# A change to a kernel

A Trainium2 kernel in raw Bass. Each change is traced through the code before it is run; then its result is given, and at the end why.

## The inputs

The reference program's inputs, by name, type and shape:

~~~text
x: float32 [6250, 128]
src: int32 [206250]
dst: int32 [206250]
edge_attr_128: float32 [206250, 128]
L0_gnn_w_self: float32 [128, 128]
L0_gnn_b_self: float32 [128]
L0_gnn_w_neigh: float32 [128, 128]
L0_gnn_b_neigh: float32 [128]
L1_gnn_u: float32 [64, 64]
L1_gnn_W1: float32 [256, 256]
L1_gnn_b1: float32 [256]
L1_gnn_W2: float32 [256, 256]
L1_gnn_b2: float32 [256]
L1_gnn_W3: float32 [448, 256]
L1_gnn_b3: float32 [256]
L1_gnn_W4: float32 [256, 128]
L1_gnn_b4: float32 [128]
L2_gnn_We: float32 [128, 128]
L2_gnn_be: float32 [128]
L2_gnn_W1: float32 [256, 128]
L2_gnn_b1: float32 [128]
L2_gnn_W2: float32 [128, 128]
L2_gnn_b2: float32 [128]
L3_gnn_W: float32 [128, 128]
L3_gnn_att_src: float32 [1, 4, 32]
L3_gnn_att_dst: float32 [1, 4, 32]
L3_gnn_bias: float32 [128]
L3_gnn_gamma: float32 [128]
L3_gnn_beta: float32 [128]
~~~

## The kernel

This version passes the check below. Parts that the changes do not touch are left out, as marked.

~~~python
from collections import namedtuple
from contextlib import ExitStack
import numpy as np
import concourse.bass as bass
from concourse import mybir
F32 = mybir.dt.float32
I32 = mybir.dt.int32
FR = mybir.dt.float32r
BF = mybir.dt.bfloat16
ALU = mybir.AluOpType
ACT = mybir.ActivationFunctionType
AX = mybir.AxisListType
P = 128
G = 4
BIG = 3.0e38
HROW = 132
HB = 136
# ... lines 18 to 23 stand in the diff
def plan(n_nodes, n_edges, n_rand):
    nb = -(-n_nodes // P)
    nt = -(-n_edges // (P * G)) * G
    lo, hi = [], []
    for b in range(nb):
        ends = []
# ... lines 30 to 33 left out
        lo.append(max(0, int(ends[0] // P)))
        hi.append(min(nt, int(-(-ends[1] // P))))
    lo[0], hi[-1] = 0, nt
# ... lines 37 to 47 stand in the diff
    at, begun = {}, {}
    for p in sorted(opens):
        for b in opens[p]:
            begun[b] = max(p, begun.get(b - 1, -far) + near, begun.get(b - 2, -far) + far)
            for k, o in enumerate(offs):
                at.setdefault(begun[b] + o, []).append((b, k))
    return at
class Serial:
    def __init__(self, tick, own, idle):
        self.tick, self.own, self.idle = tick, own, idle
        self.at, self.gone, self.steps = 16, 0, 0
    def on(self, e):
        e.wait_ge(self.tick, self.at)
        self.at, self.steps = self.at + 16, self.steps + 1
# ... lines 62 to 66 left out
    def loop(self, nc, n, steps, gathers, body):
        at, gone, before = self.at, self.gone, self.steps
# ... lines 69 to 71 left out
        assert self.steps == before + steps
        self.at, self.gone, self.steps = at + 16 * n * steps, gone + 16 * n * gathers, before + n * steps
def build(nc, n_nodes, n_edges, n_rand, a, out):
# ... lines 75 to 80 stand in the diff
    NR1 = 9
# ... lines 82 to 86 left out
    ND = 5
# ... lines 88 to 100 stand in the diff
    SLO = [min(s for s in range(NS) if B0[s] <= b <= B1[s]) for b in range(NB)]
    SHI = [max(s for s in range(NS) if B0[s] <= b <= B1[s]) for b in range(NB)]
# ... lines 103 to 108 stand in the diff
            return c.enter_context(nc.sbuf_tensor(name, shape, dt))
        def sem(name):
            return ctx.enter_context(nc.semaphore(name))
        def where(p):
# ... lines 113 to 118 stand in the diff
        ytab = nc.dram_tensor("ytab", [NBP, 128], F32)
        htab = nc.dram_tensor("htab", [NBP, HROW], F32)
        xg = nc.dram_tensor("xg", [NBP, 128], F32)
# ... lines 122 to 128 stand in the diff
        xs = sb("xs", [P, NB, P])
# ... lines 130 to 132 left out
        iob = sb("iob", [P, P], BF)
        ioc = sb("ioc", [P, S * NB], BF)
# ... lines 135 to 140 stand in the diff
        par = sb("par", [P, 3])
        ident = sb("ident", [P, P])
        onesb = sb("onesb", [P, P], BF)
# ... lines 144 to 165 left out
        indr = sb("indr", [P, P], BF)
        st = sb("st", [P, 6])
# ... lines 168 to 173 stand in the diff
        held = sb("held", [P, ND, 384])
# ... lines 175 to 181 stand in the diff
        bank = [ctx.enter_context(nc.psum_tensor(f"bank{i}", [P, 512], F32)) for i in range(8)]
        A, SUM = bank[0:2], bank[2:4]
# ... lines 184 to 191 left out
        s_src, s_idx, s_w, s_x = (sem(f"s_{n}") for n in ("src", "idx", "w", "x"))
        s_xhi, s_xlo = (sem(f"s_x{n}") for n in ("hi", "lo"))
        s_clear, s_third_v, s_third_a, s_b2w3 = (sem(f"s_{n}") for n in ("clear", "third_v", "third_a", "b2w3"))
        s_prep_v, s_prep_t, s_prep_a = (sem(f"s_prep_{n}") for n in "vta")
# ... lines 196 to 200 left out
        pre = ExitStack()
# ... lines 202 to 204 left out
        bup = sb("bup", [P, 7 * P], BF, c=pre)
        bmid = sb("bmid", [P, 7 * P], BF, c=pre)
        w3c = sb("w3c", [64, 256], c=pre)
# ... lines 208 to 225 stand in the diff
            (wA[:, 0, :], a["L0_selfT"]), (wA[:, 1, :], a["L0_neighT"]),
# ... lines 227 to 249 left out
        def prep_pool(e):
# ... lines 251 to 268 left out
            e.affine_select(out=mine[:, :], in_=mine[:, :], compare_op=ALU.is_ge, fill=0.0, base=S - 1,
                            pattern=[[S, GT]], channel_multiplier=-1).then_inc(s_const, 1)
# ... lines 271 to 276 left out
            s4 = sel[:, :, :].rearrange("q h (i j) -> q h i j", j=S)
# ... lines 278 to 283 stand in the diff
            e.dma_start(ends[:, :, :], a["dends"]).then_inc(s_idx, 16)
# ... lines 285 to 290 stand in the diff
                i = i.rearrange("(o n) -> o n", o=1) if len(i.shape) == 1 else i
# ... lines 292 to 332 stand in the diff
            e.wait_ge(s_mid, 1)
            e.tensor_copy(ioc[:, :], mid[:, :]).then_inc(s_mid, 1)
            e.tensor_copy(iob[:, :], iota[:, 0:P]).then_inc(s_mid, 1)
            e.wait_ge(s_x, 16)
            for c in range(NCB + 1):
# ... lines 338 to 344 left out
                if c:
# ... lines 346 to 348 left out
                    e.scalar_tensor_tensor(out=xhl[:, b, 0:128], in0=xs[:, b, :], scalar=SPLIT, in1=u, op0=ALU.mult,
                                           op1=ALU.subtract).then_inc(s_xhi, 1)
            e.wait_ge(s_w, W_ALL)
            e.tensor_tensor(bias[:, 0:128], bias[:, 0:128], bneigh[:, :], ALU.add).then_inc(s_third_v, 1)
            e.wait_ge(s_third_a, 1)
            e.tensor_tensor(brest, bias, bup[:, :], ALU.subtract).then_inc(s_third_v, 1)
            e.wait_ge(s_third_a, 2)
            e.wait_ge(s_clear, 1)
            e.wait_ge(s_third_v, 2)
            e.tensor_tensor(brow[64:65, :], brest[64:65, :], bmid[64:65, :], ALU.subtract).then_inc(s_third_v, 1)
# ... lines 359 to 365 stand in the diff
            e.tensor_copy(flagi[:, :], bank[0][0:1, 0:1]).then_inc(s_prep_v, 1)
        def prep_tensor(e):
# ... lines 368 to 370 left out
            e.matmul(BO[:, 0:256], cols[:, 1:2].broadcast_to([P, P]), w3[:, 2, :], start=False, stop=True).then_inc(s_b2w3, 1)
# ... lines 372 to 376 left out
            e.matmul(bank[3][:, 0:128], cols[:, 2:3].broadcast_to([P, P]), l2w1[:, 1, :], start=True,
                     stop=True).then_inc(s_prep_t, 1)
            for m in range(2):
# ... lines 380 to 386 stand in the diff
            e.activation(bias[:, 640:896], BO[:, 0:256], ACT.Copy).then_inc(s_prep_a, 1)
            e.wait_ge(s_prep_a, 1)
            e.wait_ge(s_third_v, 1)
            e.activation(bup[:, :], bias, ACT.Copy).then_inc(s_third_a, 1)
            e.wait_ge(s_third_v, 2)
            e.activation(bmid[:, :], brest, ACT.Copy).then_inc(s_third_a, 1)
            e.wait_ge(s_clear, 1)
            e.activation(brow[0:1, :], bias[0:1, :], ACT.Copy).then_inc(s_prep_a, 1)
            e.activation(brow[32:33, :], brest[32:33, :], ACT.Copy).then_inc(s_prep_a, 1)
# ... lines 396 to 411 left out
        def expected():
            s_eat = [sem(f"s_eat{i}") for i in range(NEA)]
            d0 = Dense(*(sem(f"s_{n}0") for n in Dense._fields))
            s_oh1, s_node1, s_sum1, s_kept1, s_add1, s_scaled1, s_sum3, s_kept3, s_add3 = (
                sem(f"s_{n}") for n in ("oh1", "node1", "sum1", "kept1", "add1", "scaled1", "sum3", "kept3", "add3"))
            s_ones0, s_mean0, s_turn0, s_turned0, s_lin0, s_norm0, s_root0, s_tx0, s_xT0, s_p0, s_pO0 = (
# ... lines 418 to 421 left out
            s_store0 = [sem(f"s_store0_{i}") for i in range(2)]
            s_part2 = [sem(f"s_part2_{i}") for i in range(NAT)]
            s_split2, s_full2v, s_full2a, s_sum2, s_low2, s_kept2, s_node2, s_add2, s_clear2 = (
                sem(f"s_{n}2") for n in ("split", "full_v", "full_a", "sum", "low", "kept", "node", "add", "clear"))
            s_in2, s_turn2, s_hid2, s_lin2, s_norm2, s_root2, s_tx2, s_xT2, s_h2, s_hout2 = (
# ... lines 427 to 432 left out
            held1 = sb("held1", [P, NK, 2, 384], FR, c=l1)
# ... lines 434 to 441 stand in the diff
            pk = sb("pk", [P, GT, 4], c=l3)
# ... lines 443 to 462 left out
            gathering.close()
# ... lines 464 to 471 stand in the diff
            rv1 = view(NR1, 384)
            hbf = hflat.bitcast(BF)
# ... lines 474 to 480 stand in the diff
            def landed3(s):
                return s_row3[s % NR3], 16 * sum(SIZE[w] for w in range(s % NR3, s + 1, NR3))
# ... lines 483 to 490 left out
            def slot_hots(e, s, s_oh, s_sum):
                if s >= 2:
                    e.wait_ge(s_sum, END[s - 2] + 1)
                e.tensor_tensor(slots_all(s), iota[:, 0:S].unsqueeze(1).broadcast_to([P, GT, S]),
                                slot[:, START[s]:START[s] + GT].unsqueeze(2).broadcast_to([P, GT, S]),
                                ALU.is_equal).then_inc(s_oh, 1)
            def node_hots(e, s, s_node, s_add, n, added):
                if s >= n:
# ... lines 499 to 518 stand in the diff
                for s in range(NS):
                    hots.setdefault(max(0, START[s] - GT // 2 + lag), []).append(s)
                nodes = {END[s] + lag + 8: s for s in range(NS)}
                keeps = {END[s] + lag + 9: s for s in range(NS)}
# ... lines 523 to 605 stand in the diff
                    e.wait_ge(d0.add, b + 1)
                    m = 6 * b
                    e.tensor_copy(d[:, 0:1], acc1(b, 129)[:, 128:129]).then_inc(s_mean0, 1)
                    e.wait_ge(s_mean0, m + 1)
                    e.tensor_scalar(d[:, 2:3], d[:, 0:1], 1.0, None, ALU.max).then_inc(s_mean0, 1)
                    e.tensor_scalar(d[:, 1:2], d[:, 0:1], 1.0, None, ALU.min).then_inc(s_mean0, 1)
                    e.tensor_scalar(d[:, 3:4], d[:, 0:1], 0.0, -BIG, ALU.is_equal, ALU.mult).then_inc(s_mean0, 1)
                    e.wait_ge(s_mean0, m + 2)
# ... lines 614 to 656 left out
            def tensor_post0(e, b, k):
# ... lines 658 to 672 left out
                elif k == 11:
                    e.wait_ge(s_xT0, b + 1)
# ... lines 675 to 693 stand in the diff
                    if (q - LOW0) % 2 == 0 and 0 <= c < NCB:
                        b = x_part(c)
                        e.tensor_tensor(xhl[:, b, 128:256], xs[:, b, :], xhl[:, b, 0:128].bitcast(F32), ALU.subtract).then_inc(
                            s_xlo, 1)
                    dense_hots(e, d0, q)
# ... lines 699 to 710 stand in the diff
                        scalar_post0(e, b, k)
            def tensor0(e):
                e.wait_ge(s_ones0, 1)
# ... lines 714 to 721 stand in the diff
            N1, HOTS1, NODES1, KEEPS1, ADDS1, W1 = places(
                LAG1, (0, 6, 11, 16, 21, 26, 31, 36, 37, 38, 39, 40, 45, 50, 55, 60), GT, 64)
            MLP = bank[0], bank[1], bank[4], bank[5]
            NM = len(MLP)
# ... lines 726 to 732 stand in the diff
                    for j in range(G):
                        gather(e, rv1[:, gi % NR1, j, 0:256], ptab[:, :], gi * G + j).then_inc(landed1(gi)[0], 16)
# ... lines 735 to 741 stand in the diff
# ... lines 742 to 848 left out
            def halves_to_nodes(e, b):
# ... lines 850 to 853 left out
                for s in range(SLO[b], SHI[b] + 1):
                    c = (b - B0[s]) * P
                    for h in range(2):
                        m = e.matmul(tail1(b)[:, 0:384], oh2[0:SL, s % ND, c:c + P], held1[0:SL, s % NK, h, :],
                                     start=s == SLO[b] and h == 0, stop=s == SHI[b] and h == 1)
                m.then_inc(s_add1, 1)
            def group1(gi, h=None):
# ... lines 861 to 867 stand in the diff
# ... lines 868 to 891 left out
            def tensor1(e):
                e.wait_ge(s_pO0, NB)
                told = 0
                for q in range(N1):
# ... lines 896 to 907 left out
                    if 0 <= t < NT:
                        s, i, _ = where(t)
# ... lines 910 to 918 left out
                        if t % G == G - 1 or t == END[s]:
                            w.then_inc(s_sum1, t + 1 - told)
# ... lines 921 to 953 stand in the diff
                y, hi, lo = hs[:, b, 0:128], yhl[:, b, 0:128], yhl[:, b, 128:256]
# ... lines 955 to 958 left out
                e.scalar_tensor_tensor(out=u, in0=y, scalar=SPLIT, in1=y, op0=ALU.mult, op1=ALU.subtract).then_inc(s_split2, 1)
                e.wait_ge(s_split2, 3 * c + 1)
                e.scalar_tensor_tensor(out=hi, in0=y, scalar=SPLIT, in1=u, op0=ALU.mult, op1=ALU.subtract).then_inc(s_split2, 1)
# ... lines 962 to 1022 left out
            def vector2(e):
                e.wait_ge(s_sum1, NT)
                e.wait_ge(s_add1, NB)
                for q in range(N2):
                    if q < NCB:
                        split2(e, q)
                    for u in FULL2.get(q, []):
                        if by_vector(u):
# ... lines 1031 to 1041 stand in the diff
                e.wait_ge(s_sum1, NT)
                e.wait_ge(s_add1, NB)
                for q in range(N2):
                    for u in FULL2.get(q, []):
                        if not by_vector(u):
                            e.activation(*part_ready(e, u), ACT.Copy).then_inc(s_full2a, 1)
# ... lines 1048 to 1063 stand in the diff
                        if h == 0 and g >= 2:
# ... lines 1065 to 1076 stand in the diff
            LAG3 = 4
# ... lines 1078 to 1188 left out
            def vector_post3(e, q, j):
                b, n = blocks3(q)
                o = V3 * q
                X, acc, m, r3 = hs[:, b:b + n, :], accs[:, q % 2, 0:n, :, :], mB[:, 0:n, :], rB[:, 0:n, :]
# ... lines 1193 to 1402 left out
        def any_order():
            V, S, T, GP, D = nc.vector, nc.scalar, nc.tensor, nc.gpsimd, nc.sync
# ... lines 1405 to 1582 left out
            def tiles(f, steps):
                def group(g):
# ... lines 1585 to 1587 left out
            def blocks(n_tiles, steps, body):
# ... lines 1589 to 1645 left out
def lay_out(inputs, n_nodes, n_edges, n_rand):
    nb, nt, lo, hi, first, last = plan(n_nodes, n_edges, n_rand)
# ... lines 1648 to 1653 left out
    src = np.zeros(ep, np.int32)
# ... lines 1655 to 1663 left out
    start, size, sb0, _ = groups(nt, first, last)
    head = np.ascontiguousarray(dst[1:-1].reshape(nt, P)[:, 0])
    out["dhead"] = head
# ... lines 1667 to 1678 stand in the diff
    ea = np.zeros((ep, 128), np.float32)
# ... lines 1680 to 1706 left out
~~~

## The check

Each version is built for the chip and then run in the instruction-level simulator with its race detector on. The run must end, and the outputs must be finite and agree with the reference within bounds. A version can fail by a data race, a semaphore race, a deadlock, NaN or inf, wrong values, a read of memory that it has not written, or a refusal by the build. The simulator fills memory that was never written with NaN and refuses most reads of bytes that still belong to an earlier tile. The race detector takes semaphore waits and drains, with what follows from them, as order. Queue order serves between TensorE's matmuls and transposes, except in the row-tile case below; on another engine it does not order a compute instruction's write after an earlier compute instruction's read, whatever the distance. It also counts as data races, when nothing orders them, two engines on one PSUM bank and 32-partition quadrant, reads included; two matmuls from different row tiles of one tiling mode into one bank and quadrant; and two Pool instructions in which different Q7 cores both read or both write the same 16 partitions, the cores being counted from each operand's start partition. A wait on an engine's compute instruction covers its earlier compute instructions. Most reads of SBUF or PSUM bytes last written under another tensor's name are refused, padding included.

## Change 1, to the kernel above

~~~diff
--- before.py
+++ after.py
@@ -18,6 +18,8 @@
 S = 6
 GT = P // S
 SL = S * GT
+W5 = S - 1
+GD = 31
 X2W = HROW + 5
 YW = 258
 Dense = namedtuple("Dense", "code hot adj count low sum kept node add clear")
@@ -37,11 +39,12 @@
     first = [min(b for b in range(nb) if lo[b] <= t < hi[b]) for t in range(nt)]
     last = [max(b for b in range(nb) if lo[b] <= t < hi[b]) for t in range(nt)]
     return nb, nt, lo, hi, first, last
-def groups(nt, first, last):
+def groups(nt, first, last, tiles=GT, blocks=2):
     start, t = [], 0
     while t < nt:
         start.append(t)
-        t = next((u for u in range(t + 1, min(t + GT, nt)) if last[u] - first[start[-1]] > 1), min(t + GT, nt))
+        t = next((u for u in range(t + 1, min(t + tiles, nt)) if last[u] - first[start[-1]] >= blocks),
+                 min(t + tiles, nt))
     size = [b - a for a, b in zip(start, start[1:] + [nt])]
     return start, size, [first[a] for a in start], [last[a + n - 1] for a, n in zip(start, size)]
 def tails(opens, offs, near, far):
@@ -75,6 +78,9 @@
     NB, NT, LO, HI, FIRST, LAST = plan(n_nodes, n_edges, n_rand)
     START, SIZE, B0, B1 = groups(NT, FIRST, LAST)
     NS = len(START)
+    DSTART, DSIZE, DB0, DB1 = groups(NT, FIRST, LAST, GD, 3)
+    DN = len(DSTART)
+    NDD = 3
     NG = NT // G
     NTP = -(-NT // P)
     NBP = NB * P
@@ -88,13 +94,14 @@
     NK = 4
     NU = 8
     CMID = S * NB // 2
+    BLANK = 1000.0
     CB = 6
     NCB = -(-NB // CB)
     THIRD = -(-NB // 3)
     PARTS = [min(THIRD, NB - THIRD * k) for k in range(3)]
     NAT = 4
     SPLIT = 4097.0
-    PIECE = next(n for n in range(2048, 0, -1) if NB * SL % n == 0)
+    PIECE = next(n for n in range(2048, 0, -1) if NB * P % n == 0)
     assert max(LAST[t] - FIRST[t] for t in range(NT)) <= 1 and max(B1[s] - B0[s] for s in range(NS)) <= 1
     END = [a + n - 1 for a, n in zip(START, SIZE)]
     GROUP = [s for s in range(NS) for _ in range(SIZE[s])]
@@ -103,6 +110,13 @@
     LASTS = {}
     for b in range(NB):
         LASTS.setdefault(SHI[b], []).append(b)
+    assert all(n == GD for n in DSIZE)
+    DEND = [a + n - 1 for a, n in zip(DSTART, DSIZE)]
+    DLO = [min(s for s in range(DN) if DB0[s] <= b <= DB1[s]) for b in range(NB)]
+    DHI = [max(s for s in range(DN) if DB0[s] <= b <= DB1[s]) for b in range(NB)]
+    DLASTS = {}
+    for b in range(NB):
+        DLASTS.setdefault(DHI[b], []).append(b)
     ctx = ExitStack()
     with ctx:
         def sb(name, shape, dt=F32, c=ctx):
@@ -113,6 +127,8 @@
             if p < NT:
                 return GROUP[p], p - START[GROUP[p]], SIZE[GROUP[p]]
             return NS + (p - NT) // GT, (p - NT) % GT, GT
+        def dense_where(p):
+            return p // GD, p % GD
         def wide(s):
             return (B1[s] - B0[s] + 1) * P
         ptab = nc.dram_tensor("ptab", [NBP, 256], F32)
@@ -122,7 +138,7 @@
         hg = nc.dram_tensor("hg", [NBP, HB], F32)
         ng = nc.dram_tensor("ng", [NBP, 4], F32)
         og = nc.dram_tensor("og", [NBP, 128], F32)
-        atab = nc.dram_tensor("atab", [NS * P, NB * SL], BF)
+        atab = nc.dram_tensor("atab", [DN * P, NB * P], BF)
         src = sb("src", [P, NT], I32)
         slot = sb("slot", [P, NS * GT])
         node = sb("node", [P, NS])
@@ -135,6 +151,8 @@
         iota = sb("iota", [P, 256])
         npcol = sb("npcol", [P, NB])
         oh2 = sb("oh2", [P, ND, 256], FR)
+        ohd = oh2[:, :, :].rearrange("p n c -> p (n c)")[:, 0:NDD * 3 * P].rearrange("p (n c) -> p n c", n=NDD)
+        ohdf = ohd.bitcast(F32)
         oh2f = oh2[:, :, :].bitcast(F32)
         sel = sb("sel", [G * GT, 4, SL])
         mine = sb("mine", [P, GT])
@@ -168,6 +186,7 @@
         mv = sb("mv", [P, 2])
         sd = sb("sd", [P, 2])
         small = sb("small", [P, 64])
+        dnode = small[:, 8:8 + DN]
         flag = sb("flag", [P, 8])
         flagi = sb("flagi", [1, 1], I32)
         gidx = sb("gidx", [P, 2], I32)
@@ -175,7 +194,7 @@
         gathering = ExitStack()
         halves0 = ExitStack()
         xhl = sb("xhl", [P, NB, YW], FR, c=halves0)
-        at0 = sb("at0", [P, 2, NB * SL], FR, c=halves0)
+        at0 = sb("at0", [P, 2, NB * P], FR, c=halves0)
         halves0.close()
         ring = sb("ring", [P, RING], c=gathering)
         oh = sb("oh", [P, 2, GT * (SL + S)], c=gathering)
@@ -208,18 +227,23 @@
         u0 = sb("u0", [64, 1], c=pre)
         l2e = sb("l2e", [P, P], c=pre)
         attb = sb("attb", [P, 2, P], c=pre)
-        ends = sb("ends", [P, 4, NTP], I32, c=pre)
-        span = sb("span", [P, 4, NTP], c=pre)
+        ends = sb("ends", [P, 8, NTP], I32, c=pre)
+        span = sb("span", [P, 8, NTP], c=pre)
         over0 = sb("over0", [P, 2, CB * P], c=pre)
         tmp = sb("tmp", [P, NT], c=pre)
         sbase = sb("sbase", [P, NS], I32, c=pre)
         dslot = sb("dslot", [P, NS], I32, c=pre)
+        dbase = sb("dbase", [P, 3, DN], I32, c=pre)
+        dout = sb("dout", [P, DN], c=pre)
         place = sb("place", [P, GT], c=pre)
         mid = sb("mid", [P, S * NB], c=pre)
         odd = sb("odd", [P, GT + GT % 2], c=pre)
         hflat = hs[:, :, :].rearrange("p a b -> p (a b)")
-        bias, brest = (hflat[:, 3 * NT + i * 7 * P:3 * NT + (i + 1) * 7 * P] for i in range(2))
-        d_cur, d_nxt, d_head = (hflat[:, i * NT:(i + 1) * NT].bitcast(I32) for i in range(3))
+        heldf = held[:, :, :].rearrange("p n c -> p (n c)")
+        bias, brest = (heldf[:, i * 7 * P:(i + 1) * 7 * P] for i in range(2))
+        d_head, d_cur, d_nxt = (hflat[:, i * NT:(i + 1) * NT].bitcast(I32) for i in range(3))
+        off0 = hflat[0:1, 2 * NT:3 * NT].bitcast(I32)
+        code0 = hflat[:, 3 * NT:4 * NT]
         def x_part(c):
             return slice(CB * c, min(CB * c + CB, NB))
         WEIGHTS = [
@@ -278,6 +302,7 @@
             e.affine_select(out=s4, in_=s4, compare_op=ALU.not_equal, fill=1.0, base=0,
                             pattern=[[-1, 4], [-4, GT], [0, S]], channel_multiplier=1).then_inc(s_const, 1)
             e.memset(brow[:, :], 0.0).then_inc(s_clear, 1)
+            e.memset(at0[:, 0, :].bitcast(F32), 0.0).then_inc(s_clear, 1)
         def prep_sync(e):
             e.dma_start(d_cur, a["dstT"]).then_inc(s_idx, 16)
             e.dma_start(d_head, a["dhead"].partition_broadcast(P)).then_inc(s_idx, 16)
@@ -285,6 +310,7 @@
             e.dma_start(d_nxt, a["nxtT"]).then_inc(s_idx, 16)
             e.dma_start(dslot[0:SL, :], a["dslots"]).then_inc(s_idx, 16)
             e.dma_start(sbase[:, :], a["gbase"].partition_broadcast(P)).then_inc(s_idx, 16)
+            e.dma_start(dbase[:, :, :], a["dgroups"].partition_broadcast(P)).then_inc(s_idx, 16)
             e.dma_start(xs[:, :, :], a["x_pad"].rearrange("(b p) f -> p b f", p=P)).then_inc(s_x, 16)
             e.dma_start(src[:, :], a["srcT"]).then_inc(s_src, 16)
             for o, i in WEIGHTS:
@@ -292,41 +318,60 @@
                 e.dma_start(o, i).then_inc(s_w, 16)
         def prep_vector(e):
             e.memset(slot[:, :], -1.0).then_inc(s_prep_v, 1)
-            e.wait_ge(s_idx, 96)
+            e.wait_ge(s_idx, 112)
             e.wait_ge(s_prep_v, 1)
             e.tensor_tensor(slot[:, 0:NT], d_cur, d_head, ALU.subtract).then_inc(s_prep_v, 1)
             e.tensor_tensor(span[:, 0, :], ends[:, 0, :], ends[:, 2, :], ALU.subtract).then_inc(s_prep_v, 1)
-            e.tensor_tensor(span[:, 3, :], ends[:, 1, :], ends[:, 2, :], ALU.subtract).then_inc(s_prep_v, 1)
-            e.tensor_tensor(span[:, 2, :], ends[:, 1, :], ends[:, 0, :], ALU.subtract).then_inc(s_prep_v, 1)
-            e.wait_ge(s_prep_v, 4)
-            e.tensor_tensor(span[:, 1, :], span[:, 3, :], ends[:, 3, :], ALU.subtract).then_inc(s_prep_v, 1)
-            e.wait_ge(s_prep_v, 6)
-            e.tensor_reduce(flag[:, 0:1], span[:, 0, :], AX.X, ALU.min).then_inc(s_prep_v, 1)
-            e.tensor_reduce(flag[:, 1:2], span[:, 1, :], AX.X, ALU.max).then_inc(s_prep_v, 1)
-            e.tensor_reduce(flag[:, 4:5], span[:, 2, :], AX.X, ALU.max).then_inc(s_prep_v, 1)
+            e.tensor_tensor(span[:, 5, :], ends[:, 1, :], ends[:, 2, :], ALU.subtract).then_inc(s_prep_v, 1)
+            e.tensor_tensor(span[:, 6, :], ends[:, 1, :], ends[:, 0, :], ALU.subtract).then_inc(s_prep_v, 1)
+            e.tensor_tensor(span[:, 3, :], ends[:, 4, :], ends[:, 0, :], ALU.subtract).then_inc(s_prep_v, 1)
+            e.scalar_tensor_tensor(out=span[:, 4, :], in0=ends[:, 0, :], scalar=float(S + W5 - 1 - P), in1=ends[:, 7, :],
+                                   op0=ALU.add, op1=ALU.subtract).then_inc(s_prep_v, 1)
+            e.wait_ge(s_prep_v, 7)
+            e.tensor_tensor(span[:, 7, :], span[:, 5, :], ends[:, 3, :], ALU.subtract).then_inc(s_prep_v, 1)
+            e.tensor_tensor(span[:, 2, :], span[:, 6, :], ends[:, 6, :], ALU.add).then_inc(s_prep_v, 1)
+            e.tensor_tensor(span[:, 1, :], span[:, 3, :], ends[:, 5, :], ALU.subtract).then_inc(s_prep_v, 1)
+            e.wait_ge(s_prep_v, 10)
+            e.tensor_reduce(flag[:, 0:1], span[:, 0:2, :], AX.XY, ALU.min).then_inc(s_prep_v, 1)
+            e.tensor_reduce(flag[:, 1:2], span[:, 7, :], AX.X, ALU.max).then_inc(s_prep_v, 1)
+            e.tensor_reduce(flag[:, 4:5], span[:, 2:5, :], AX.XY, ALU.max).then_inc(s_prep_v, 1)
             e.tensor_tensor(tmp[:, :], d_nxt, d_cur, ALU.subtract).then_inc(s_prep_v, 1)
-            e.wait_ge(s_prep_v, 10)
+            e.wait_ge(s_prep_v, 14)
             e.tensor_reduce(flag[:, 2:3], tmp[:, :], AX.X, ALU.min).then_inc(s_prep_v, 1)
-            e.wait_ge(s_prep_v, 11)
+            e.wait_ge(s_prep_v, 15)
             e.tensor_tensor(tmp[:, 0:NT - 1], d_cur[:, 1:NT], d_cur[:, 0:NT - 1], ALU.subtract).then_inc(s_prep_v, 1)
-            e.wait_ge(s_prep_v, 12)
+            e.wait_ge(s_prep_v, 16)
             e.tensor_reduce(flag[:, 3:4], tmp[:, 0:NT - 1], AX.X, ALU.min).then_inc(s_prep_v, 1)
-            e.wait_ge(s_prep_v, 13)
+            e.wait_ge(s_prep_v, 17)
             e.tensor_scalar(flag[:, 0:1], flag[:, 0:1], 0.0, None, ALU.is_lt).then_inc(s_prep_v, 1)
             e.tensor_scalar(flag[:, 1:2], flag[:, 1:2], 0.0, None, ALU.is_ge).then_inc(s_prep_v, 1)
             e.tensor_scalar(flag[:, 2:3], flag[:, 2:3], 0.0, None, ALU.is_lt).then_inc(s_prep_v, 1)
             e.tensor_scalar(flag[:, 3:4], flag[:, 3:4], 0.0, None, ALU.is_le).then_inc(s_prep_v, 1)
             e.tensor_scalar(flag[:, 4:5], flag[:, 4:5], float(S), None, ALU.is_ge).then_inc(s_prep_v, 1)
-            e.wait_ge(s_prep_v, 18)
+            e.wait_ge(s_prep_v, 22)
             e.tensor_reduce(flag[:, 5:6], flag[:, 0:5], AX.X, ALU.add).then_inc(s_prep_v, 1)
+            e.tensor_tensor(tmp[:, 0:NT - 1], d_cur[:, 0:NT - 1], d_head[:, 1:NT], ALU.is_equal).then_inc(s_prep_v, 1)
+            e.tensor_copy(code0[:, NT - 1:NT], slot[:, NT - 1:NT]).then_inc(s_prep_v, 1)
+            e.wait_ge(s_prep_v, 25)
+            e.scalar_tensor_tensor(out=code0[:, 0:NT - 1], in0=tmp[:, 0:NT - 1], scalar=float(W5), in1=slot[:, 0:NT - 1],
+                                   op0=ALU.mult, op1=ALU.max).then_inc(s_prep_v, 1)
+            heads0 = d_head[0:1, :].rearrange("p (s i) -> p s i", i=GD)
+            e.tensor_tensor(off0.rearrange("p (s i) -> p s i", i=GD), heads0, heads0[:, :, 0:1].broadcast_to([1, DN, GD]),
+                            ALU.subtract).then_inc(s_prep_v, 1)
             e.wait_ge(s_const, 12)
             e.tensor_tensor(place[:, :], place[:, :], mine[:, :], ALU.mult).then_inc(s_prep_v, 1)
             e.tensor_tensor(odd[:, 0:GT], odd[:, 0:GT], mine[:, :], ALU.mult).then_inc(s_prep_v, 1)
-            e.wait_ge(s_prep_v, 21)
+            e.tensor_scalar(dbase[:, 0, :], dbase[:, 0, :], npcol[:, 0:1], None, ALU.subtract).then_inc(s_prep_v, 1)
+            e.wait_ge(s_prep_v, 30)
             e.tensor_reduce(small[:, 0:1], place[:, :], AX.X, ALU.add).then_inc(s_prep_v, 1)
             e.tensor_reduce(par[:, 0:1], odd[:, 0:GT], AX.X, ALU.add).then_inc(s_prep_v, 1)
             e.tensor_tensor(node[0:SL, :], dslot[0:SL, :], sbase[0:SL, :], ALU.subtract).then_inc(s_prep_v, 1)
-            e.wait_ge(s_prep_v, 24)
+            e.tensor_tensor(dout[:, :], dbase[:, 0, :], dbase[:, 2, :], ALU.subtract).then_inc(s_prep_v, 1)
+            e.tensor_tensor(dnode, dbase[:, 0, :], dbase[:, 1, :], ALU.subtract).then_inc(s_prep_v, 1)
+            e.wait_ge(s_prep_v, 35)
+            e.tensor_scalar(dout[:, :], dout[:, :], float(W5), BLANK, ALU.is_ge, ALU.mult).then_inc(s_prep_v, 1)
+            e.wait_ge(s_prep_v, 36)
+            e.tensor_tensor(dnode, dnode, dout[:, :], ALU.add).then_inc(s_prep_v, 1)
             e.tensor_scalar(node[0:SL, :], node[0:SL, :], small[0:SL, 0:1], None, ALU.add).then_inc(s_prep_v, 1)
             e.tensor_scalar(par[:, 1:2], par[:, 0:1], -1.0, 1.0, ALU.mult, ALU.add).then_inc(s_prep_v, 1)
             e.tensor_copy(par[:, 2:3], par[:, 0:1]).then_inc(s_prep_v, 1)
@@ -359,7 +404,7 @@
             for s in range(2):
                 e.tensor_tensor(attb[:, s, :], attb[:, s, :], w3l[:, 0:128], ALU.mult).then_inc(s_prep_v, 1)
             for s in range(2):
-                e.wait_ge(s_prep_v, 28 + s)
+                e.wait_ge(s_prep_v, 41 + s)
                 e.tensor_reduce(w3l[:, 128 + 4 * s:132 + 4 * s], heads(attb[:, s, :]), AX.X, ALU.add).then_inc(
                     s_prep_v, 1)
             e.wait_ge(s_prep_t, 7)
@@ -380,7 +425,7 @@
                 e.matmul(bank[4][:, m:m + 1], w3c[:, m * P:(m + 1) * P], u0[:, :], start=True, stop=False)
                 e.matmul(bank[4][:, m:m + 1], b3r[0:1, m * P:(m + 1) * P], onec[0:1, 0:1], start=False,
                          stop=True).then_inc(s_prep_t, 1)
-            e.wait_ge(s_prep_v, 19)
+            e.wait_ge(s_prep_v, 23)
             e.matmul(bank[0][0:1, 0:1], flag[:, 5:6], onec[:, :], start=True, stop=True).then_inc(s_prep_t, 1)
         def prep_scalar(e):
             e.wait_ge(s_b2w3, 1)
@@ -434,8 +479,9 @@
             over1 = sb("over1", [P, 2, 384], c=l1)
             l1.close()
             o = NU * (P + 352) // 2
-            gint, low, code = (hflat[:, o + 2 * GT * i:o + 2 * GT * (i + 1)].rearrange("p (u c) -> p u c", u=2)
+            gint, low, code = (hflat[:, o + 2 * GD * i:o + 2 * GD * (i + 1)].rearrange("p (u c) -> p u c", u=2)
                                for i in range(3))
+            assert o + 6 * GD <= 2 * NT
             gint = gint.bitcast(I32)
             l3 = ExitStack()
             hots = sb("hots", [P, GT, S], c=l3)
@@ -464,8 +510,8 @@
             halves2 = ExitStack()
             yhl = sb("yhl", [P, NB, 256], FR, c=halves2)
             over = sb("over", [P, 2, CB * P], c=halves2)
-            adjb = sb("adjb", [P, NAT, THIRD * SL], BF, c=halves2)
-            adj = sb("adj", [P, 3, THIRD * SL], FR, c=halves2)
+            adjb = sb("adjb", [P, NAT, THIRD * P], BF, c=halves2)
+            adj = sb("adj", [P, 3, THIRD * P], FR, c=halves2)
             halves2.close()
             def view(n, w):
                 return ring[:, 0:n * G * w].rearrange("p (n g f) -> p n g f", n=n, g=G)
@@ -474,7 +520,7 @@
             hotU = hbf[:, 0:NU * P].rearrange("p (n c) -> p n c", n=NU)
             hotV = hbf[:, NU * P:NU * (P + 352)].rearrange("p (n c) -> p n c", n=NU)
             ADJ = bank[1], bank[4], bank[5]
-            AT = tuple(at0[:, i, :].rearrange("p (b c) -> p b c", c=SL) for i in range(2))
+            AT = tuple(at0[:, i, :].rearrange("p (b c) -> p b c", c=P) for i in range(2))
             rv3 = ring[:, 0:NR3 * GT * HROW].rearrange("p (t f) -> p t f", f=HROW)
             def landed1(gi):
                 return s_row[gi % NR1], 64 * (gi // NR1 + 1)
@@ -499,20 +545,29 @@
                     e.wait_ge(s_add, added)
                 e.tensor_scalar(oh2[0:SL, s % n, 0:wide(s)], iota[0:SL, 0:wide(s)], node[0:SL, s:s + 1], None,
                                 ALU.is_equal).then_inc(s_node, 1)
+            def dense_nodes(e, s, s_node, s_add):
+                if s >= NDD:
+                    e.wait_ge(s_add, DB1[s - NDD] + 1)
+                n = DB1[s] - DB0[s] + 1
+                m = e.tensor_scalar(ohd[:, s % NDD, 0:2 * P], iota[:, :], dnode[:, s:s + 1], None, ALU.is_equal)
+                if n > 2:
+                    m = e.tensor_scalar(ohd[:, s % NDD, 2 * P:3 * P], iota[:, 0:P], 2.0 * P, dnode[:, s:s + 1], ALU.add,
+                                        ALU.is_equal)
+                m.then_inc(s_node, 1)
             def acc1(b, w):
                 o = 0 if w > 256 else b % 2 * 256
                 return bank[0][:, o:o + w]
             def tail1(b):
                 return bank[6 + b % 2]
-            def add_nodes(e, b, w, c0, s_node, s_kept, per, s_read, reads, s_add):
-                e.wait_ge(s_node, SHI[b] + 1)
-                e.wait_ge(s_kept, per * (SHI[b] + 1))
+            def add_nodes(e, b, w, c0, s_node, s_kept, s_read, reads, s_add):
+                e.wait_ge(s_node, DHI[b] + 1)
+                e.wait_ge(s_kept, DHI[b] + 1)
                 if b:
                     e.wait_ge(s_read, reads * b)
-                for s in range(SLO[b], SHI[b] + 1):
-                    c = (b - B0[s]) * P
-                    m = e.matmul(acc1(b, w), oh2f[0:SL, s % ND, c:c + P], held[0:SL, s % ND, c0:c0 + w], start=s == SLO[b],
-                                 stop=s == SHI[b])
+                for s in range(DLO[b], DHI[b] + 1):
+                    c = (b - DB0[s]) * P
+                    m = e.matmul(acc1(b, w), ohdf[:, s % NDD, c:c + P], held[:, s % NDD, c0:c0 + w], start=s == DLO[b],
+                                 stop=s == DHI[b])
                 m.then_inc(s_add, 1)
             def places(lag, offs, near, far):
                 hots = {}
@@ -523,83 +578,100 @@
                 adds = {END[s] + lag + GT + 1: s for s in range(NS)}
                 at = tails({END[s] + lag + GT + 1: bs for s, bs in LASTS.items()}, offs, near, far)
                 return max(at) + 1, hots, nodes, keeps, adds, at
+            def dense_places(lag, offs, near, far):
+                nodes = {DEND[s] + lag + 8: s for s in range(DN)}
+                keeps = {DEND[s] + lag + 9: s for s in range(DN)}
+                adds = {DEND[s] + lag + GT + 1: s for s in range(DN)}
+                at = tails({DEND[s] + lag + GT + 1: bs for s, bs in DLASTS.items()}, offs, near, far)
+                return max(at) + 1, nodes, keeps, adds, at
             def codes(e, d, s):
-                n = SIZE[s]
-                c = slice(START[s], START[s] + n)
+                c = slice(DSTART[s], DSTART[s] + GD)
                 if s:
                     e.wait_ge(d.code, 5 * s)
-                e.tensor_scalar(gint[:, 0, 0:n], src[:, c], P - 1, None, ALU.bitwise_and).then_inc(d.code, 1)
-                e.tensor_scalar(gint[:, 1, 0:n], src[:, c], 7, None, ALU.arith_shift_right).then_inc(d.code, 1)
+                e.tensor_scalar(gint[:, 0, :], src[:, c], P - 1, None, ALU.bitwise_and).then_inc(d.code, 1)
+                e.tensor_scalar(gint[:, 1, :], src[:, c], 7, None, ALU.arith_shift_right).then_inc(d.code, 1)
                 if s >= 2:
-                    e.wait_ge(d.hot, 2 * (END[s - 2] + 1))
+                    e.wait_ge(d.hot, 2 * (DEND[s - 2] + 1))
                 e.wait_ge(d.code, 5 * s + 2)
-                e.tensor_copy(low[:, s % 2, 0:n], gint[:, 0, 0:n]).then_inc(d.code, 1)
-                e.scalar_tensor_tensor(out=code[:, s % 2, 0:n], in0=gint[:, 1, 0:n], scalar=float(S), in1=slot[:, c],
+                e.tensor_copy(low[:, s % 2, :], gint[:, 0, :]).then_inc(d.code, 1)
+                e.scalar_tensor_tensor(out=code[:, s % 2, :], in0=code0[:, c], scalar=float(NB), in1=gint[:, 1, :],
                                        op0=ALU.mult, op1=ALU.add).then_inc(d.code, 1)
                 e.wait_ge(d.code, 5 * s + 4)
-                e.tensor_scalar(code[:, s % 2, 0:n], code[:, s % 2, 0:n], -float(CMID), None, ALU.add).then_inc(d.code, 1)
+                e.tensor_scalar(code[:, s % 2, :], code[:, s % 2, :], -float(CMID), None, ALU.add).then_inc(d.code, 1)
             def dense_hots(e, d, q):
-                s, i, n = where(q)
+                s, i = dense_where(q)
                 if q == 0:
                     codes(e, d, 0)
-                if i == n // 2 and s + 1 < NS:
+                if i == GD // 2 and s + 1 < DN:
                     codes(e, d, s + 1)
                 if q < NT:
                     if i == 0:
                         e.wait_ge(d.code, 5 * s + 5)
                     if q >= NU:
-                        e.wait_ge(d.adj, q - NU + 1)
+                        e.wait_ge(d.adj, q - NU + 2)
                     e.tensor_scalar(hotU[:, q % NU, :], iob[:, :], low[:, s % 2, i:i + 1], None, ALU.is_equal).then_inc(
                         d.hot, 1)
                     e.tensor_scalar(hotV[:, q % NU, 0:S * NB], ioc[:, :], code[:, s % 2, i:i + 1], None,
                                     ALU.is_equal).then_inc(d.hot, 1)
-            def dense_counts(e, d, q):
+            def offsets(e, s):
+                return nc.values_load_multi_w_load_instructions(
+                    off0[0:1, DSTART[s]:DSTART[s] + GD], engines=[e.engine], min_val=0, max_val=P - W5,
+                    skip_runtime_bounds_check_because="the flag that chose this path bounds each offset in its group")[1]
+            def dense_counts(e, d, q, at):
                 if 1 <= q <= NT:
                     t = q - 1
-                    s, i, _ = where(t)
+                    s, i = dense_where(t)
+                    if i == 0:
+                        at[:] = offsets(e, s)
                     e.wait_ge(d.adj, t + 1)
+                    if i == 0 and s == 1:
+                        e.wait_ge(d.clear, 1)
                     if i == 0 and s >= 2:
                         e.wait_ge(d.sum, s - 1)
                         e.wait_ge(s_store0[s % 2], 16 * (s // 2))
-                    e.activation(AT[s % 2][:, :, S * i:S * i + S],
-                                 ADJ[t % 3][:, 0:S * NB].rearrange("p (b j) -> p b j", j=S), ACT.Copy).then_inc(d.count, 1)
+                    e.activation(AT[s % 2][:, :, bass.ds(at[i], W5)],
+                                 ADJ[t % 3][:, 0:W5 * NB].rearrange("p (j b) -> p b j", b=NB), ACT.Copy).then_inc(d.count, 1)
             def halves_kept(e, d, s):
                 e.wait_ge(d.sum, s + 1)
-                if s >= ND:
-                    e.wait_ge(d.add, B1[s - ND] + 1)
-                e.activation(held[0:SL, s % ND, 128:YW], SUM[s % 2][0:SL, 128:YW], ACT.Copy).then_inc(d.low, 1)
+                if s >= NDD:
+                    e.wait_ge(d.add, DB1[s - NDD] + 1)
+                e.activation(held[:, s % NDD, 128:YW], SUM[s % 2][:, 128:YW], ACT.Copy).then_inc(d.low, 1)
             def halves_added(e, d, s):
-                h = held[0:SL, s % ND, 128:256]
+                h = held[:, s % NDD, 128:256]
                 e.wait_ge(d.low, s + 1)
-                e.tensor_tensor(h, SUM[s % 2][0:SL, 0:128], h, ALU.add).then_inc(d.kept, 1)
+                e.tensor_tensor(h, SUM[s % 2][:, 0:128], h, ALU.add).then_inc(d.kept, 1)
             def dense_adjacency(e, d, q):
                 if q < NT:
                     e.wait_ge(d.hot, 2 * q + 2)
                     if q >= 3:
                         e.wait_ge(d.count, q - 2)
-                    e.matmul(ADJ[q % 3][:, 0:S * NB], hotU[:, q % NU, :], hotV[:, q % NU, 0:S * NB], start=True,
-                             stop=True).then_inc(d.adj, 1)
+                    m = e.matmul(ADJ[q % 3][:, 0:W5 * NB], hotU[:, q % NU, :], hotV[:, q % NU, 0:W5 * NB], start=True,
+                                 stop=q == 0)
+                    if q:
+                        m = e.matmul(ADJ[q % 3][:, 0:NB], hotU[:, (q - 1) % NU, :], hotV[:, (q - 1) % NU, W5 * NB:S * NB],
+                                     start=False, stop=True)
+                    m.then_inc(d.adj, 1)
             LAG0 = 1
             LOW0 = GT // 2 + 1
             def dense_sums(e, d, q):
                 if q < LAG0:
                     return
-                g, i, n = where(q - LAG0)
+                g, i = dense_where(q - LAG0)
                 g = g - 1
-                if 0 <= g < NS:
+                if 0 <= g < DN:
                     if i == 0:
-                        e.wait_ge(d.count, END[g] + 1)
+                        e.wait_ge(d.count, DEND[g] + 1)
                         if g >= 2:
                             e.wait_ge(d.kept, g - 1)
-                    for h in range(NB * i // n, NB * (i + 1) // n):
+                    for h in range(NB * i // GD, NB * (i + 1) // GD):
                         if g == 0 and h % CB == 0:
                             e.wait_ge(s_xlo, h // CB + 1)
-                        m = e.matmul(SUM[g % 2][0:SL, 0:YW], AT[g % 2][:, h, :], xhl[:, h, :], start=h == 0,
+                        m = e.matmul(SUM[g % 2][:, 0:YW], AT[g % 2][:, h, :], xhl[:, h, :], start=h == 0,
                                      stop=h == NB - 1)
-                    if i == n - 1:
+                    if i == GD - 1:
                         m.then_inc(d.sum, 1)
-            N0, _, NODES0, KEEPS0, ADDS0, W0 = places(
-                GT + LAG0, (10, 12, 16, 22, 32, 33, 34, 43, 44, 45, 49, 54, 59, 61), GT, 64)
+            N0, NODES0, KEEPS0, ADDS0, W0 = dense_places(
+                GD + LAG0, (10, 12, 16, 22, 32, 33, 34, 43, 44, 45, 49, 54, 59, 61), GT, 64)
             def vector_post0(e, b, k):
                 n, d, x, o = 5 * b, nd[:, b, :], xs[:, b, :], tail1(b)
                 if k == 0:
@@ -675,19 +747,20 @@
                     e.matmul(o[:, 0:256], xT[:, 0, :], w1x[:, :], start=True, stop=False)
                     e.matmul(o[:, 0:256], onesb[:, :], brow[:, 128:384], start=False, stop=True).then_inc(s_p0, 1)
             def pool0(e):
-                for s in range(NS):
-                    e.wait_ge(d0.count, END[s] + 1)
+                e.memset(at0[:, 1, :].bitcast(F32), 0.0).then_inc(d0.clear, 1)
+                for s in range(DN):
+                    e.wait_ge(d0.count, DEND[s] + 1)
                     e.dma_start(atab[s * P:(s + 1) * P, :].rearrange("p (k c) -> p k c", c=PIECE),
                                 at0[:, s % 2, :].bitcast(F32).rearrange("p (k c) -> p k c", c=PIECE)).then_inc(
                         s_store0[s % 2], 16)
-                e.wait_ge(d0.sum, NS)
+                e.wait_ge(d0.sum, DN)
                 for p in range(2):
-                    e.wait_ge(s_store0[p], 16 * len(range(p, NS, 2)))
+                    e.wait_ge(s_store0[p], 16 * len(range(p, DN, 2)))
                 e.memset(oh[:, :, :], 0.0).then_inc(d0.clear, 1)
             def vector0(e):
                 e.wait_ge(s_src, 16)
                 e.wait_ge(s_mid, 3)
-                e.wait_ge(s_prep_v, 32)
+                e.wait_ge(s_prep_v, 45)
                 e.memset(xhl[:, :, 256:YW].bitcast(F32), 1.0).then_inc(s_ones0, 1)
                 for q in range(N0):
                     c = (q - LOW0) // 2
@@ -699,12 +772,13 @@
                     if q - 8 in KEEPS0:
                         halves_added(e, d0, KEEPS0[q - 8])
                     if q in NODES0:
-                        node_hots(e, NODES0[q], d0.node, d0.add, ND, B1[max(0, NODES0[q] - ND)] + 1)
+                        dense_nodes(e, NODES0[q], d0.node, d0.add)
                     for b, k in W0.get(q, []):
                         vector_post0(e, b, k)
             def scalar0(e):
+                at = []
                 for q in range(N0):
-                    dense_counts(e, d0, q)
+                    dense_counts(e, d0, q, at)
                     if q in KEEPS0:
                         halves_kept(e, d0, KEEPS0[q])
                     for b, k in W0.get(q, []):
@@ -714,8 +788,8 @@
                 for q in range(N0):
                     dense_adjacency(e, d0, q)
                     dense_sums(e, d0, q)
-                    for b in LASTS.get(ADDS0.get(q), []):
-                        add_nodes(e, b, 129, 128, d0.node, d0.kept, 1, s_mean0, 6, d0.add)
+                    for b in DLASTS.get(ADDS0.get(q), []):
+                        add_nodes(e, b, 129, 128, d0.node, d0.kept, s_mean0, 6, d0.add)
                     for b, k in W0.get(q, []):
                         tensor_post0(e, b, k)
             LAG1 = 4 * G
@@ -726,7 +800,7 @@
             def pool1(e):
                 e.wait_ge(s_ptab, 16 * NB)
                 for p in range(2):
-                    e.wait_ge(s_store0[p], 16 * len(range(p, NS, 2)))
+                    e.wait_ge(s_store0[p], 16 * len(range(p, DN, 2)))
                 for gi in range(NG):
                     if gi >= NR1:
                         e.wait_ge(s_sum1, G * (gi - NR1 + 1))
@@ -735,7 +809,7 @@
             def sync1(e):
                 e.wait_ge(s_ptab, 16 * NB)
                 for p in range(2):
-                    e.wait_ge(s_store0[p], 16 * len(range(p, NS, 2)))
+                    e.wait_ge(s_store0[p], 16 * len(range(p, DN, 2)))
                 for gi in range(NG):
                     if gi >= NR1:
                         e.wait_ge(s_sum1, G * (gi - NR1 + 1))
@@ -861,7 +935,7 @@
                 return rv1[:, gi % NR1, :, 0:256] if h is None else rv1[:, gi % NR1, 2 * h:2 * h + 2, 0:256]
             def vector1(e):
                 e.wait_ge(s_ptab, 16 * NB)
-                e.wait_ge(d0.clear, 1)
+                e.wait_ge(d0.clear, 2)
                 for q in range(N1):
                     m = (q - 3) // 2
                     gi = m // 2
@@ -921,33 +995,34 @@
                             told = t + 1
                     for b, k in W1.get(q, []):
                         tensor_post1(e, b, k)
-            N2, _, NODES2, KEEPS2, ADDS2, W2 = places(
+            N2, NODES2, KEEPS2, ADDS2, W2 = dense_places(
                 0, (8, 14, 20, 26, 32, 33, 34, 35, 36, 42, 48, 54, 60, 62), GT, 64)
             def by_vector(u):
                 return u > 3 and u % 2 == 1
             def full2(u):
                 v = by_vector(u)
                 return s_full2v if v else s_full2a, sum(by_vector(w) == v for w in range(u + 1))
+            LEAD2 = 16
             FULL2 = {}
-            for u in range(3 * NS):
-                FULL2.setdefault(max(0, START[u // 3] + SIZE[u // 3] * (u % 3) // 3 - 11), []).append(u)
+            for u in range(3 * DN):
+                FULL2.setdefault(max(0, DSTART[u // 3] + GD * (u % 3) // 3 - LEAD2), []).append(u)
             def pool2(e):
-                e.wait_ge(s_sum2, 3 * NS)
+                e.wait_ge(s_sum2, 3 * DN)
                 e.memset(oh[:, :, :], 0.0).then_inc(s_clear2, 1)
             def sync2(e):
                 e.wait_ge(s_sum1, NT)
                 e.wait_ge(s_mlp, 2 * NG)
-                for u in range(3 * NS):
+                for u in range(3 * DN):
                     if u >= NAT:
                         e.wait_ge(*full2(u - NAT))
-                    c, n = u % 3 * THIRD * SL, PARTS[u % 3] * SL
+                    c, n = u % 3 * THIRD * P, PARTS[u % 3] * P
                     e.dma_start(adjb[:, u % NAT, 0:n], atab[u // 3 * P:(u // 3 + 1) * P, c:c + n]).then_inc(
                         s_part2[u % NAT], 16)
             def part_ready(e, u):
                 e.wait_ge(s_part2[u % NAT], 16 * (u // NAT + 1))
                 if u >= 3:
                     e.wait_ge(s_sum2, u - 2)
-                n = PARTS[u % 3] * SL
+                n = PARTS[u % 3] * P
                 return adj[:, u % 3, 0:n], adjb[:, u % NAT, 0:n]
             def split2(e, c):
                 b = slice(CB * c, min(CB * c + CB, NB))
@@ -1031,11 +1106,11 @@
                             e.tensor_copy(*part_ready(e, u)).then_inc(s_full2v, 1)
                     if q - 1 in KEEPS2:
                         s = KEEPS2[q - 1]
-                        h = held[0:SL, s % ND, :]
+                        h = held[:, s % NDD, :]
                         e.wait_ge(s_low2, s + 1)
-                        e.tensor_tensor(h[:, 128:256], SUM[s % 2][0:SL, 0:128], h[:, 0:128], ALU.add).then_inc(s_kept2, 1)
+                        e.tensor_tensor(h[:, 128:256], SUM[s % 2][:, 0:128], h[:, 0:128], ALU.add).then_inc(s_kept2, 1)
                     if q in NODES2:
-                        node_hots(e, NODES2[q], s_node2, s_add2, ND, B1[max(0, NODES2[q] - ND)] + 1)
+                        dense_nodes(e, NODES2[q], s_node2, s_add2)
                     for b, k in W2.get(q, []):
                         vector_post2(e, b, k)
             def scalar2(e):
@@ -1048,16 +1123,16 @@
                     if q in KEEPS2:
                         s = KEEPS2[q]
                         e.wait_ge(s_sum2, 3 * s + 3)
-                        if s >= ND:
-                            e.wait_ge(s_add2, B1[s - ND] + 1)
-                        e.activation(held[0:SL, s % ND, 0:128], SUM[s % 2][0:SL, 128:256], ACT.Copy).then_inc(s_low2, 1)
+                        if s >= NDD:
+                            e.wait_ge(s_add2, DB1[s - NDD] + 1)
+                        e.activation(held[:, s % NDD, 0:128], SUM[s % 2][:, 128:256], ACT.Copy).then_inc(s_low2, 1)
                     for b, k in W2.get(q, []):
                         scalar_post2(e, b, k)
             def tensor2(e):
                 e.wait_ge(s_yout1, NB)
                 for q in range(N2):
-                    g, i, n = where(q)
-                    for h in range(NB * i // n, NB * (i + 1) // n) if g < NS else ():
+                    g, i = dense_where(q)
+                    for h in range(NB * i // GD, NB * (i + 1) // GD) if g < DN else ():
                         u, c = 3 * g + h // THIRD, h % THIRD
                         if c == 0:
                             e.wait_ge(*full2(u))
@@ -1065,12 +1140,12 @@
                             e.wait_ge(s_kept2, g - 1)
                         if g == 0 and h % CB == 0:
                             e.wait_ge(s_split2, 3 * (h // CB) + 3)
-                        m = e.matmul(SUM[g % 2][0:SL, 0:256], adj[:, u % 3, c * SL:c * SL + SL], yhl[:, h, :],
+                        m = e.matmul(SUM[g % 2][:, 0:256], adj[:, u % 3, c * P:c * P + P], yhl[:, h, :],
                                      start=h == 0, stop=h == NB - 1)
                         if c == PARTS[u % 3] - 1:
                             m.then_inc(s_sum2, 1)
-                    for b in LASTS.get(ADDS2.get(q), []):
-                        add_nodes(e, b, 128, 128, s_node2, s_kept2, 1, s_in2, 1, s_add2)
+                    for b in DLASTS.get(ADDS2.get(q), []):
+                        add_nodes(e, b, 128, 128, s_node2, s_kept2, s_in2, 1, s_add2)
                     for b, k in W2.get(q, []):
                         tensor_post2(e, b, k)
             L3A, L3B, L3G, L3C = 1, 2, 3, 4
@@ -1667,12 +1742,19 @@
     slots = np.full((len(start), GT), npad, np.int32)
     for g, (a0, n) in enumerate(zip(start, size)):
         slots[g, :n] = head[a0:a0 + n]
-    ends = np.zeros((4, -(-nt // P) * P), np.int32)
+    ends = np.zeros((8, -(-nt // P) * P), np.int32)
     ends[0, :nt], ends[1, :nt] = head, dst[1:-1].reshape(nt, P)[:, -1]
     ends[2, :nt] = [P * b for b in first]
     ends[3] = 1
     ends[3, :nt] = [P * (c - b + 1) for b, c in zip(first, last)]
-    out["dends"] = np.ascontiguousarray(ends.reshape(4, -1, P).transpose(2, 0, 1))
+    dstart, dsize, db0, _ = groups(nt, first, last, GD, 3)
+    ends[4, :nt - 1], ends[4, nt - 1] = head[1:], head[-1]
+    ends[5, :nt - 1] = 1
+    ends[6, nt - 1] = 1
+    ends[7, :nt] = np.repeat(head[dstart], dsize)
+    out["dends"] = np.ascontiguousarray(ends.reshape(8, -1, P).transpose(2, 0, 1))
+    out["dgroups"] = np.stack([head[dstart], np.array([P * b for b in db0], np.int32),
+                               head[np.array(dstart) + np.array(dsize) - 1]]).astype(np.int32)
     out["dslots"] = np.ascontiguousarray(np.repeat(slots, S, axis=1).T)
     out["gbase"] = np.array([P * b for b in sb0], np.int32)
     out["src1"] = src
~~~

### Trace

1. Hunks in order.
 - `W5 = 5`, `GD = 31`; `groups` takes `tiles` and `blocks`.
 - `DSTART`, `DB0`, `DB1`, `DN`, `NDD = 3`; `PIECE` divides `NB * P`; `DLO`, `DHI`, `DLASTS`.
 - `atab` becomes [DN\*P, NB\*P]; `at0` becomes [P, 2, NB\*P].
 - `ohd` is a view of `oh2`, `dnode` of `small`; new `dbase`, `dout`; `ends` and `span` have 8 rows.
 - `bias` and `brest` move to `held`; `off0` and `code0` are new views of `hs`.
 - Pool clears `at0[:, 0]` in preparation and `at0[:, 1]` in `pool0`.
 - `prep_vector` gains flags and codes; `s_idx` target 112, `s_prep_v` end 45.
 - Layer 0: `dense_nodes`, `codes`, `offsets`, `dense_counts` at register offsets, `dense_adjacency` with two matmuls, `dense_sums`.
 - Layer 2 uses the same groups with full 128 partitions; `lay_out` adds `ends` rows and `dgroups`.

2. `s_prep_v` by hand: memset 1, `slot` 2, spans 3 to 7, wait 7; spans 8 to 10, wait 10; reduces 11 to 13, `tmp` 14; flag 2 is 15, `tmp` 16, flag 3 is 17; compares 18 to 22; flag 5 is 23, `tmp` 24, `code0` 25 and 26, `off0` 27; 28 to 30; 31 to 35; `dout` 36; 37 to 40; `attb` 41 and 42 against `41 + s`; reduces 43 and 44; `flagi` 45. The matmul wait of 23 covers `flag[:, 5:6]`. `s_idx` has seven DMAs, 112. All agree.

3. Are the rows of `span` a sound guard? Row 1 demands next head minus head at least 1, and row 3, inside `span[:, 2:5, :]`, demands it below 6. So heads step by 1 to 5. Row 4 is offset + 10 - 128 < 6, hence offset at most 123, which is `P - W5`. Padding columns give 0, 0, 0, 0, -118 and -1, and pass. The guard holds.

4. Does an edge on the next tile's head get lost? `code0` is `max(5*equal, slot)`. A slot of 5 implies the next head, since the step is at most 5. Code 5 sits at columns 5\*NB to 6\*NB of `hotV`; the second matmul of tile q reads it from tile q-1 and adds into columns 0 to NB with `start=False`, after a first matmul with `start=True` on the same bank. TensorE order serves there. Slot reuse waits `q - NU + 2`, which covers that extra reader: for q = 8, adj >= 2 covers matmul 1, the second reader of slot 0. Closed.

5. Stale columns in `AT` from group s-2: within a group, windows of 5 with steps at most 5 leave no gap from offset 0 to the last window's end. Columns past it keep old counts, finite because both halves are cleared. `dout` is 1000 where head + p minus last head is at least 5 (given that `npcol` column 0 holds -p, whose definition is left out), so no column of `ohd` up to 383 matches. Finite rows times zero are dropped.

6. Group storage: `held[:, s % 3]` and `ohd` for s wait `DB1[s - 3] + 1`. Could that wait need group s itself? From the end of s-3 to the start of s lie 63 tiles. Heads advance at most 5 per tile, and with spans near 4 this is about 250 nodes, roughly two blocks, with the plan's margin below one block. A cycle is not shown.

7. Order of steps in layer 0: the sums of group g end at tensor step 31g+62; the counts for g+2 begin at scalar step 31g+63 with `e.wait_ge(d.sum, s - 1)`; tensor step 31g+62 needs only counts up to tile 31g+59. Sums begin at 31g+32 after count 31g+31, which needs adjacency step 31g+30. No deadlock. `s_store0` waits 16\*(s//2), one store per earlier use.

8. Clearing: `at0[:, 1]` increments `d0.clear` to 1, scalar waits for it at s = 1, and the later `oh` memset makes 2, which `vector1` now awaits. `at0[:, 0]` is cleared before the path is chosen; the crossing into `expected` is left out. `hs` bytes: hot rings and codes end at 1920 + 186 = 2106, asserted at most 2\*NT, so `off0` and `code0` are not overwritten by them. `bias` and `brest` need 1792 of 1920 floats in `held`. Whether 31 registers are reused per group is builder behaviour that no line shows.

9. The count write itself: `e.activation(AT[s % 2][:, :, bass.ds(at[i], W5)], ... ).then_inc(d.count, 1)`. Before, tile i wrote `S * i:S * i + S`, disjoint from its neighbours. Now tile t writes offsets o to o+4 in every block, and tile t+1 writes from o' with o' - o between 1 and 5. By step 3, 30 steps total at most 123, an average of 4.1, so some step is below 5 and two windows share columns. With o = 8 and o' = 12, column 12 is written twice, and the second value must win, since the first tile's is zero there.

10. What orders the two writes? Both run on ScalarE. Tile t waits `e.wait_ge(d.adj, t + 1)`, set by matmul t, which waited `e.wait_ge(d.count, q - 2)`, at q = t count t-2. That covers activations 0 to t-3 only. For t = 10: adj >= 11, matmul 10 waited count >= 8, tiles 0 to 7. Tile 9 is uncovered, and tile 8 too. The `d.clear`, `d.sum` and store waits occur only at i = 0. No wait on `d.count` stands on the scalar queue.

11. Can queue order serve instead? The check grants it among TensorE instructions and takes waits and drains as order. The Trainium skill's PSUM page calls the ScalarE queue strict FIFO, yet its VectorE page shows consecutive same-engine instructions without a semaphore passing stale data, so issue order is not completion. The kernel's own preparation puts `e.wait_ge(s_prep_v, 1)` between the memset of `slot` and the next write of it. The overlap of step 9 has nothing like it.

12. Weighing: counts, guards, codes and slot reuse close. The pair of overlapping activations in `AT` is unordered from the first group and occurs on every run of the dense path. The remaining doubt is whether the detector treats write after write on one ScalarE queue as ordered; the stated check names only write after read explicitly. The forecast is a data race in the count writes to `at0`, with a clean run as the alternative if that queue order is honoured.

Verdict before the run: it fails with a data race (chance of passing: 42 in 100).

### Result

The version failed with a data race.

~~~text
RaceCondition: Single-core race (core 0)
WRITE(at0) without proper synchronization with prior op WRITE(at0) which is Activation instruction #10, but this WRITE is only synchronized with Activation instructions through #9.
Prior Instruction I-28015 : ACT Activation out=[dt.float32r@at0_set:R[Activation_tmp_28013][[12544, 128], [128, 49], [1, 5]]] in=[dt.float32@bank1_set:[[512, 128], [1, 49], [49, 5]], 0, 1, 0] func=ActivationFunctionType.Copy  update:S[s_count0]++1
Current Instruction I-28021 : ACT Activation out=[dt.float32r@at0_set:R[Activation_tmp_28019][[12544, 128], [128, 49], [1, 5]]] in=[dt.float32@bank4_set:[[512, 128], [1, 49], [49, 5]], 0, 1, 0] func=ActivationFunctionType.Copy  update:S[s_count0]++1
~~~

## Trying a fix

Steps 9 and 10 found it. The prior write, Activation #10 (I-28015), copies from bank1, which is `ADJ[0]`; the current one, I-28021, copies the next tile from bank4. It is ordered only through #9, and both write `at0`. The repair must order each count copy after its predecessor.

~~~diff
--- before.py
+++ after.py
@@ -625,4 +625,6 @@
                         at[:] = offsets(e, s)
                     e.wait_ge(d.adj, t + 1)
+                    if i:
+                        e.wait_ge(d.count, t)
                     if i == 0 and s == 1:
                         e.wait_ge(d.clear, 1)
~~~

Before tile t's copy, `d.count` can reach exactly t, so the new wait covers the previous copy of the group and cannot block on later work. Group starts change halves, and `d.sum` covers the half's older writes. No increment is added, so all counts stand. What remains is a fault that this early stop hid: group storage of three, the left-out crossing that orders `at0[:, 0]`, or space reuse in layer 2. A pass is more likely. Chance of passing: 77 in 100.

The patched version passed the check.

The run confirms that ordering the copies inside a group lets the dense path end with agreeing outputs; the patched version was not run on a chip. The patch cures the fault. `if i:` leaves group starts to their older waits and adds no increment. It also orders neighbouring copies whose windows are disjoint, as they are at a step of 5. The printed lines show no second place to mend.

## Why change 1 failed

The race detector's rule, shown by the message, is that ScalarE queue order does not order a write after an overlapping write; the stated check credits waits and drains, with what follows from them. Disjoint columns per tile, `S * i:S * i + S`, had made such order unnecessary.

Harm on a chip is not shown: the Trainium skill's ScalarE page says back-to-back ACTIVATEs overlap by about 93 ns, and no run here tells whether these two writes could land out of order.

The trace in hindsight. Steps 9 and 10 decided it: windows overlap, and count t-2 leaves tiles t-2 and t-1 uncovered. Step 10's example, tile 10, is sound; the reported pair is likelier tiles 0 and 1, where no `d.count` wait exists at all.

A false statement, taken over the whole scalar queue, is in step 10: "The `d.clear`, `d.sum` and store waits occur only at i = 0". `halves_kept`, on the same queue, waits `d.sum` at `s + 1` elsewhere; it does not order neighbouring tiles.

The result settles step 12's doubt: this detector rejects unordered write after write on ScalarE. The patched version's pass shows that step 6's cycle and step 8's register reuse did not fail in that run. Step 6 miscounted, as 62 tiles lie between those groups and 63 is the number of head steps; it also used a guessed span near 4, and its bound of at most 5 per tile points the wrong way, since excluding a cycle needs a least advance. Steps 5 and 8 leaned on left-out lines, and step 10's claim about the scalar queue also needs the unprinted `scalar_post0`.

To carry over. When writes at fixed disjoint offsets become writes at register offsets that can overlap, check that each write is ordered after the completion of the previous write to those bytes, by a wait, a drain or a chain of waits through another engine. Outside TensorE, being on the same queue does not serve as order between the overlapping accesses of two compute instructions for this check.
